# A change to a kernel

A Trainium2 kernel in raw Bass. Each change is traced through the code before it is run; then its result is given, and at the end why.

## The inputs

From the reference program:

~~~python
kernel_name = 'mk_recurrent_d2_jaxref_r8_09fd78'
~~~

The reference program's inputs, by name, type and shape:

~~~text
L0_attn_x: float32 [8, 256, 256]
L0_attn_Wq: float32 [256, 256]
L0_attn_Wk: float32 [256, 64]
L0_attn_Wv: float32 [256, 64]
L0_attn_Wo: float32 [256, 256]
L0_ffn_norm_w: float32 [256]
L0_ffn_gate_w: float32 [16, 256]
L0_ffn_gate_b: float32 [16]
L0_ffn_w1: float32 [16, 512, 256]
L0_ffn_b1: float32 [16, 512]
L0_ffn_w2: float32 [16, 256, 256]
L0_ffn_b2: float32 [16, 256]
L1_attn_wq: float32 [256, 256]
L1_attn_wk: float32 [256, 256]
L1_attn_wv: float32 [256, 256]
L1_attn_wo: float32 [256, 256]
L1_ffn_wq_gate: int32 [704, 256]
L1_ffn_s_gate: float32 [704]
L1_ffn_wq_up: int32 [704, 256]
L1_ffn_s_up: float32 [704]
L1_ffn_wq_down: int32 [256, 704]
L1_ffn_s_down: float32 [256]
~~~

## The kernel

This version passes the check below. Parts that the changes do not touch are left out, as marked.

~~~python
from contextlib import ExitStack
import numpy as np
import concourse.bass as bass
from concourse import mybir
ALU = mybir.AluOpType
ACT = mybir.ActivationFunctionType
AX = mybir.AxisListType
F32 = mybir.dt.float32
F32R = mybir.dt.float32r
BF16 = mybir.dt.bfloat16
F16 = mybir.dt.float16
I32 = mybir.dt.int32
U32 = mybir.dt.uint32
P = 128
B, T, D = 8, 256, 256
QT = T // P
KC = D // P
NT = B * QT
H0, G0, HD0 = 32, 8, 8
H1, HD1 = 16, 16
E, TOPK, I = 16, 4, 256
BLOCKS = NT * TOPK + E - 1
BPB = 12
HID = 704
HC = (HID + P - 1) // P
ROWS = [min(P, HID - c * P) for c in range(HC)]
EPS = 1e-5
BIG = float(2.0 ** 100)
ALPHA, LIMIT = 1.702, 7.0
NOT_A_LOGIT = -3.0e38
CHOSEN = 3.0e38
def build(nc, a, out):
    t_rows = nc.dram_tensor("normed_rows", [NT * P, D], F32).ap()
    y_rows = nc.dram_tensor("expert_rows", [BLOCKS * P, D], F32).ap()
    s_rows = nc.dram_tensor("attention_rows", [(NT + QT) * P, D], F32).ap()
    with ExitStack() as ctx:
        def sb(name, shape, dt=F32):
            return ctx.enter_context(nc.sbuf_tensor(name, shape, dt))
# ... lines 39 to 42 left out
        m["ident_bf"] = sb("ident_bf", [P, P], BF16)
        m["row_mask"] = sb("row_mask", [P, P], BF16)
# ... lines 45 to 69 left out
        m["ring"] = ctx.enter_context(nc.psum_tensor("ring", [P, 4 * 512], F32))
        m["bank"] = [m["ring"][:, i * 512:(i + 1) * 512] for i in range(4)]
        m["bank"] += [ctx.enter_context(nc.psum_tensor(f"bank{i}", [P, 512], F32)) for i in range(4, 8)]
        s1 = sems(nc, ctx, LAYER1_SEMS + LAYER1_COUNTS)
        s1["s_stored"] = ctx.enter_context(nc.semaphore("s_stored"))
        layer0(nc, a, m, t_rows, y_rows, s_rows, s1)
        layer1(nc, a, m, y_rows, s_rows, out, s1)
def sems(nc, ctx, names):
    return {n: ctx.enter_context(nc.semaphore(n)) for n in names}
class Chain:
    def __init__(self, eng, sem, base=0):
        self.eng, self.sem, self.base, self.n = eng, sem, base, 0
    def then(self, ins):
        self.n += 1
        ins.then_inc(self.sem, 1)
        return ins
    def wait(self):
        self.eng.wait_ge(self.sem, self.base + self.n)
    def link(self, ins):
        self.then(ins)
        self.wait()
# ... lines 91 to 103 left out
def layer1_tiles(m):
    parts, at, spare = {}, 0, m["w2"][:].rearrange("p k n -> p (k n)")
    for name, columns in (("v", QT * H1 * 32), ("s_gate", HC), ("s_up", HC), ("s_both", HC), ("s_down", D)):
        parts[name] = spare[:, at:at + columns]
        at += columns
    assert at <= spare.shape[1]
    parts["kT"] = m["kT_qT"][:].rearrange("p c j t -> p j c t")
    parts["v"] = parts["v"].rearrange("p (i h d) -> p i h d", i=QT, d=32)
    return parts
# ... lines 113 to 118 left out
HEAD_STEPS = QT * (TOPK + 2 + 2) + 3 + 11
RSQRT_STEPS = 11
def rsqrt(nc, c, v, y, w):
    c.link(nc.vector.tensor_single_scalar(w.bitcast(I32), v.bitcast(I32), 1, ALU.logical_shift_right))
    c.link(nc.vector.tensor_scalar(y.bitcast(I32), w.bitcast(I32), -1.0, float(0x5F3759DF), ALU.mult, ALU.add))
    for _ in range(3):
        c.link(nc.vector.tensor_tensor(w, y, y, ALU.mult))
        c.link(nc.vector.scalar_tensor_tensor(out=w, in0=w, scalar=-0.5, in1=v, op0=ALU.mult, op1=ALU.mult))
        c.link(nc.vector.scalar_tensor_tensor(out=y, in0=w, scalar=1.5, in1=y, op0=ALU.add, op1=ALU.mult))
CONSTS = 21
CH = 4
CHUNKS = NT
def weave(attention, other, steps):
    tick, attending, beside = 0, True, True
    while attending or beside:
        if attending:
            attending = next(attention, "end") != "end"
        for _ in range(steps.get(tick, 0) if attending else 1):
            beside = beside and next(other, "end") != "end"
        tick += 1
def batches(eng, batch):
    batch(0, 0, 0, 0)
    with eng.Fori(1, B - 1) as b:
        batch(b, b * BPB - BPB, b * (BPB // 2) - BPB // 2, BPB)
    done = (B - 2) * BPB
    batch(B - 1, done, done // 2, BLOCKS - done)
def layer0(nc, a, m, t_rows, y_rows, s_rows, s1):
    x, mr, bank = m["x"], m["mean_rstd"], m["bank"]
    C, MISC, HB, TB, YB = bank[2:4], bank[4], bank[5], bank[6], bank[7]
    RING = bank[0:4]
    PAIR = [m["ring"][:, 1024 * n:1024 * n + 1024] for n in range(2)]
    HJ = H0 // 4
    QKV = D + 2 * G0 * HD0
    ROT = D + G0 * HD0
    ROW_FILLS, KEY_PAIRS = 3 * HJ, 3 * G0 // 2
    HALF = KEY_PAIRS // 2
    HEAD_TICKS, TAIL_TICKS = 4, 8
    EXPERTS_AT = {1: 1, 2: 1, 4: 1, 7: 2, 9: 1, 11: 1, 13: 2, 15: 1, 17: 1, 19: 2, 21: 1, 23: 1, 25: 2, 27: 1, 28: 1,
                  29: 4, 33: 2, 36: 1, 39: 1, 41: 2, 43: 1, 45: 1, 48: 2, 51: 1, 54: 1, 57: 2, 60: 1,
                  61: 1, 62: 2, 63: 1, 64: 1, 65: 2, 66: 2, 68: 1, 69: 1}
    LAST_AT = {**{t: n for t, n in EXPERTS_AT.items() if t <= 29}, 31: 1, 33: 2, 34: 1, 36: 1, 38: 1, 40: 1,
               41: 1, 57: 1, 60: 1, 63: 1, 66: 1}
    ROUTE_AT = {0: 1, 1: 1, 2: 2, 3: 2, 4: 1, 6: 1, 8: 1, 10: 1, 33: 1, 40: 1, 45: 1, 46: 1, 56: 1, 61: 1, 65: 1, 70: 1}
    with ExitStack() as ctx:
        def sb(name, shape, dt=F32):
            return ctx.enter_context(nc.sbuf_tensor(name, shape, dt))
# ... lines 165 to 176 left out
        x_in = [ctx.enter_context(nc.semaphore(f"x_in{c}")) for c in range(NT // CH)]
# ... lines 178 to 184 left out
        def carve(n, dt=None):
            part = spare[:, taken[0]:taken[0] + n]
            taken[0] += n
            assert taken[0] <= spare.shape[1]
            return part if dt is None else part.bitcast(dt)
# ... lines 190 to 233 left out
        before, ones = carve(P // 2, BF16), carve(P // 2, BF16)
# ... lines 235 to 239 left out
        place_of = work[:, 5, P:P + P // 2].bitcast(F16).rearrange("p (w n k) -> p w n k", w=2, n=NT)
        reached = work[0:BLOCKS, 5, P + P // 2:P + P // 2 + E]
        expert_no = work[0:BLOCKS, 5, P + P // 2 + E:P + P // 2 + E + 1]
        lanes = [part.bitcast(F16).rearrange("p (k l) -> p k l", k=TOPK)
                 for part in (rows_in[:, 0, :], rows_in[:, 1, :], work[:, 0, :], work[:, 6, :])]
        numbers = work[:, 2:5, :].rearrange("p n i -> p (n i)")[:, 0:2 * TOPK * BLOCKS].bitcast(F16).rearrange(
            "p (u k l) -> p u k l", u=4, k=TOPK)
        xv = a["x"].rearrange("b (i p) d -> p (b i) d", p=P)
        def starting(head, attention):
            yield from head
            yield from attention
        ROUTE_STEPS = 2 + 2 * (B // 2) + 3 + CHUNKS // 4 + 1
        block = ctx.enter_context(nc.Block())
        @block.sync
        def _(sp):
# ... lines 255 to 260 left out
            constants = [(m["ident"][:], a["ident"]), (gate_w, a["gate_w"].rearrange("(c p) e -> p c e", p=P)),
# ... lines 262 to 264 left out
                         (w_o[:], a["wo0"].rearrange("(c p) n -> p c n", p=P)), (cos[:], a["cos"]), (sin[:], a["sin"]),
                         (m["ident_bf"][:], a["ident_bf"]), (m["row_mask"][:], a["row_mask"])]
            constants += [(b12[32 * part:32 * part + E, :], a["b12"]) for part in range(3)]
            constants += [(before, a["before"]), (multiples, a["multiples"]),
# ... lines 269 to 275 left out
            def routing():
                for w in range(2):
                    for b in range(B // 2 * w, B // 2 * w + B // 2):
                        n = b * QT
                        sp.wait_ge(s["t_made"], n + QT)
                        sp.dma_start(t_rows.rearrange("(i p) d -> p i d", p=P)[:, n:n + QT, :],
                                     t[:, n:n + QT, :]).then_inc(stored[b % 2], 16)
                    yield
                sp.wait_ge(s["shaped"], 1)
                for _ in range(ROUTE_STEPS - 2):
                    yield
            def head():
                for _ in range(HEAD_TICKS):
                    yield
            coming, full = layer1_data(m), HID // P
            def batch(b, first, pairs, blocks):
                last = blocks == BLOCKS - (B - 2) * BPB
                def attention():
                    for _ in range(29):
                        yield
                    sp.wait_ge(s["max_rows"], 1 + 2 * b + 2)
                    for h in range(2):
                        for w in range(4):
# ... lines 299 to 304 left out
                    if last:
                        sp.wait_ge(s["key_scores"], 1 + KEY_PAIRS * B)
                        sp.wait_ge(s["beyond_set"], 2)
                        for w in range(1, 4):
                            sp.dma_start(m["shift"][32 * w:32 * w + 1].rearrange("p n j t -> p (n j) t").bitcast(F32),
                                         beyond[32 * w:32 * w + 1, :].bitcast(F32).unsqueeze(1).broadcast_to([1, 8, 3 * P])
                                         ).then_inc(s1["shift_whole"], 16)
                    for _ in range(TAIL_TICKS - 1):
# ... lines 313 to 317 left out
                def load_layer1():
                    sp.wait_ge(s["hidden"], 1 + BLOCKS)
                    columns = "(c p) n -> p c n"
                    for dst, src in ((coming["raw_gate"], a["w_gate"].rearrange(columns, p=P)),
# ... lines 322 to 330 left out
                def experts():
                    for k in range(blocks + 1 if blocks else 0):
                        if k < blocks:
                            yield
                        if k >= 1:
                            if last and k == blocks - 1:
                                load_layer1()
                            yield
# ... lines 339 to 345 left out
                    if last:
                        sp.wait_ge(s["y_psum"], 1 + BLOCKS)
                        for name in ("s_gate", "s_up"):
                            sp.dma_start(tiles1[name][:, 0:full], a[name]).then_inc(s1["scales_in"], 16)
# ... lines 350 to 364 left out
            sp.wait_ge(s1["shift_whole"], 16 * 3)
            sp.wait_ge(s["y_stored"], 1 + 16 * BLOCKS)
            for u in range(2):
                sp.wait_ge(stored[u], 16 * (B // 2))
        @block.gpsimd
        def _(pool):
            def gather(n, u):
                nc.gpsimd.tensor_copy(rows_no[:, u:u + 1], m["block_tokens"][:, bass.ds(n, 1)]).then_inc(s["picked"], 1)
                pool.wait_ge(s["picked"], 1 + 2 * n + 2)
                nc.gpsimd.tensor_tensor(carrier[:, 1:2], carrier[:, 0:1], carrier[:, 0:1], ALU.add).then_inc(s["picked"], 1)
                nc.gpsimd.indirect_dma_start(rows_in[:, u, :], None, t_rows,
                                             bass.IndirectOffsetOnAxis(rows_no[:, u:u + 1], 0)).then_inc(gathered[u], 16)
# ... lines 377 to 404 left out
            def layer1_rows(i):
                if i == 0:
                    pool.wait_ge(gathered[0], 16 * ((BLOCKS + 1) // 2))
                    pool.wait_ge(gathered[1], 16 * (BLOCKS // 2))
                    pool.wait_ge(s["y_stored"], 1 + 16 * BLOCKS)
                for k in range(TOPK):
                    pool.indirect_dma_start(coming["rows"][:, i * TOPK + k, :], None, y_rows,
                                            bass.IndirectOffsetOnAxis(m["slots"][:, i, k:k + 1], 0)).then_inc(first_rows[i], 16)
# ... lines 413 to 426 left out
            def head():
                for _ in range(HEAD_TICKS):
                    yield
            def batch(b, first, pairs, blocks):
                last = blocks == BLOCKS - (B - 2) * BPB
                ahead = 0 if last else 3
                def attention():
# ... lines 434 to 436 left out
                    for q in range(KEY_PAIRS):
                        gp, u = q // 3 % 2, q % 3
                        if u >= 1 and not (last and q >= HALF):
                            pool.wait_ge(s["probs"], 1 + KEY_PAIRS * b + q + 1)
                            n = 1 + 2 * (q // 3) + u - 1
# ... lines 442 to 449 left out
                        yield
                        if q % HALF == HALF - 1:
                            for _ in range(4):
                                yield
                    for _ in range(TAIL_TICKS):
                        yield
                def experts():
                    def gather_ahead(k):
                        if k + 2 < blocks + ahead:
                            pool.wait_ge(s["rows_turned"], 1 + (first + k) + 1)
                            pool.wait_ge(gathered[k % 2], 16 * (pairs + k // 2 + 1))
                            gather(first + k + 2, k % 2)
# ... lines 462 to 472 left out
                    if last:
# ... lines 474 to 477 left out
                        yield
                        pool.wait_ge(s["y_psum"], 1 + BLOCKS)
                        pool.memset(tiles1["v"], 0.0).then_inc(s1["tiles_cleared"], 1)
                        pool.wait_ge(s1["tiles_cleared"], 1)
# ... lines 482 to 494 left out
        def _(pe):
            pe.wait_ge(s["consts_in"], 16 * CONSTS)
            def routing():
                def turn(pair):
                    for u in range(2):
                        pe.wait_ge(s["t_made"], 4 * pair + 2 * u + 2)
                        for k in range(KC):
                            for i in range(QT):
                                ins = pe.transpose((HB, TB)[u][:, (k * QT + i) * P:(k * QT + i + 1) * P],
                                                   t[:, (2 * pair + u) * QT + i, k * P:(k + 1) * P], m["ident"][:])
                        ins.then_inc(s["t_turned"], 1)
                def score(pair):
                    for u in range(2):
                        b = 2 * pair + u
                        pe.wait_ge(s["t_cols"], b + 1)
                        for i in range(QT):
                            for k in range(KC):
                                n = b * QT + i
                                ins = pe.matmul(YB[:, n * E:n * E + E], tT[:, u, k, i * P:(i + 1) * P],
                                                gate_w[:, k, :], start=(k == 0), stop=(k == KC - 1))
                        ins.then_inc(s["logit_psum"], 1)
# ... lines 516 to 523 left out
                pe.wait_ge(s["mask_bf"], 1)
                pe.matmul(HB[:, 0:NT * E], before, mk_bf, start=True, stop=True)
                for n in range(1, NT):
                    pe.matmul(HB[:, n * E:NT * E], ones, mk_bf[:, 0:(NT - n) * E],
                              start=False, stop=True, skip_group_check=True)
                for n in range(NT):
                    ins = pe.matmul(TB[:, 0:E], ones, mk_bf[:, n * E:(n + 1) * E], start=(n == 0), stop=(n == NT - 1))
                ins.then_inc(s["counted"], 1)
                yield
                yield
                yield
                pe.wait_ge(s["experts_found"], 2)
                pe.transpose(TB[0:1, 0:BLOCKS], expert_no, m["ident"][0:BLOCKS, 0:BLOCKS]).then_inc(s["experts_turned"], 1)
                for c in range(CHUNKS):
                    pe.wait_ge(s["lanes_made"], c + 1)
                    pe.wait_ge(s["numbers_made"], c + 1)
                    for k in range(TOPK):
                        ins = pe.matmul(YB[:, 0:BLOCKS], lanes[c % 4][:, k, :], numbers[:, c % 4, k, :],
                                        start=(c == 0 and k == 0), stop=(c == CHUNKS - 1 and k == TOPK - 1))
                    ins.then_inc(s["onehot_used"], 1)
                    if c % 4 == 3 and c < CHUNKS - 1:
                        yield
                pe.wait_ge(s["experts_turned"], 1)
                pe.wait_ge(s["experts_known"], 1)
                turn_rows(0, 0, 0)
                yield
            def turn_rows(first, pairs, k):
                n = first + k
                pe.wait_ge(gathered[k % 2], 16 * (pairs + k // 2 + 1))
                pe.wait_ge(s["rows_cols"], 1 + n)
                for c in range(KC):
                    ins = pe.transpose(TB[:, c * P:(c + 1) * P], rows_in[:, k % 2, c * P:(c + 1) * P], m["ident"][:])
                ins.then_inc(s["rows_turned"], 1)
            def turn_xn(b):
                pe.wait_ge(s["xn_made"], 1 + QT * b + QT)
                for k in range(KC):
                    for i in range(QT):
                        ins = pe.transpose(RING[0][:, (k * QT + i) * P:(k * QT + i + 1) * P],
                                           xn[:, i, k * P:(k + 1) * P], m["ident"][:])
                ins.then_inc(s["xn_turned"], 1)
            def project(b):
                pe.wait_ge(s["xn_cols"], 1 + b + 1)
                pe.wait_ge(s["ctx_out"], 1 + 2 * b)
                for i in range(QT):
                    for k in range(KC):
                        ins = pe.matmul(C[i][:, 0:QKV], xnT[:, k, i * P:(i + 1) * P], w_qkv[:, k, :],
                                        start=(k == 0), stop=(k == KC - 1))
                    ins.then_inc(s["qkv_psum"], 1)
            def head():
                yield
                turn_xn(0)
                yield
                project(0)
                yield
                yield
            def batch(b, first, pairs, blocks):
                last = blocks == BLOCKS - (B - 2) * BPB
                def attention():
                    pe.wait_ge(s["probs"], 1 + KEY_PAIRS * b)
                    for f in range(4):
                        if f == 0:
                            pe.wait_ge(s["stacked"], 1 + 2 * b + 2)
                        for c in range(2):
                            for i in range(QT):
                                ins = pe.transpose(RING[f][:, (c * QT + i) * P:(c * QT + i + 1) * P],
                                                   qs[:, i, (2 * f + c) * P:(2 * f + c + 1) * P], m["ident"][:])
                        ins.then_inc(s["q_turned"], 1)
                        yield
                    pe.wait_ge(s["s_made"], 1 + b)
                    for h in range(2):
                        for i in range(QT):
                            ins = pe.transpose(MISC[:, (h * QT + i) * P:(h * QT + i + 1) * P],
                                               ks[:, i, h * P:(h + 1) * P], m["ident"][:])
                    ins.then_inc(s["k_turned"], 1)
                    yield
                    pe.wait_ge(s["k_cols"], 1 + 4 * b + 4)
                    pe.wait_ge(s["q_cols"], 1 + 4 * b + 4)
                    for f in range(ROW_FILLS):
                        hj, u = f // 3, f % 3
                        if f >= 4:
                            pe.wait_ge(s["row_max"], 1 + ROW_FILLS * b + f - 3)
                        o = RING[f % 4]
                        if u == 0:
                            pe.matmul(o[:], qT[:, hj, 0:P], kT[:, hj // 4, :, 0:P], start=True, stop=False)
                            ins = pe.matmul(o[:], m["ident_bf"][:], m["row_mask"][:].unsqueeze(1).broadcast_to([P, 4, P]),
                                            start=False, stop=True)
                        else:
                            pe.matmul(o[:], qT[:, hj, P:T], kT[:, hj // 4, 2 * u - 2:2 * u, :], start=True, stop=False)
                            ins = pe.matmul(o[:].rearrange("p (g t) -> p g t", g=2)[:, :, P:T], m["ident_bf"][:],
                                            m["row_mask"][:].unsqueeze(1).broadcast_to([P, 2, P]), start=False, stop=True)
                        ins.then_inc(s["row_scores"], 1)
                        yield
                    pe.wait_ge(s["row_max"], 1 + ROW_FILLS * b + ROW_FILLS)
                    for i in range(QT):
                        ins = pe.transpose(MISC[0:H0, i * P:(i + 1) * P], nmax[:, i, :], m["ident"][:])
                    ins.then_inc(s["max_turned"], 1)
                    yield
                    def context(h):
                        pe.wait_ge(s["probs" if last and h == 1 else "masked"], 1 + KEY_PAIRS * b + HALF * h + HALF)
                        for w in range(4):
                            pe.matmul(C[0][32 * w:32 * w + 32, :], v[:, 0, 4 * h + w, :], p0[:, w, :, 0:P],
                                      start=True, stop=True)
                        for w in range(4):
                            pe.matmul(C[1][32 * w:32 * w + 32, :], v[:, 0, 4 * h + w, :], p0[:, w, :, P:T],
                                      start=True, stop=False)
                        for w in range(4):
                            ins = pe.matmul(C[1][32 * w:32 * w + 32, :], v[:, 1, 4 * h + w, :], p1[:, w, :, :],
                                            start=False, stop=True)
                        ins.then_inc(s["ctx_psum"], 1)
                    def turn_context(n):
                        pe.wait_ge(s["ctx_out"], 1 + 2 * b + n // 2 + 1)
                        if n == 0:
                            pe.wait_ge(s["max_rows"], 1 + 2 * b + 2)
                        else:
                            pe.wait_ge(s["ctx_norm"], 1 + 4 * b + n)
                        for j in range(4):
                            ins = pe.transpose(MISC[:, j * P:(j + 1) * P], ctx_sb[:, n % 2, j * P:(j + 1) * P], m["ident"][:])
                        ins.then_inc(s["ctx_turned"], 1)
                    if blocks == 0:
                        pe.wait_ge(s["shaped"], 1)
                    for q in range(KEY_PAIRS):
                        h, gp, u = q // HALF, q // 3 % 2, q % 3
                        if u == 0:
                            pe.wait_ge(shift_in[q // 3], 1 + 32 * (b + 1))
                        if q == HALF + 2:
                            pe.wait_ge(s["ctx_out"], 1 + 2 * b + 1)
                        elif q >= 2:
                            pe.wait_ge(s["probs"], 1 + KEY_PAIRS * b + (q if q == HALF + 1 else q - 1))
                        slot = q % 2 if q <= HALF else (q + 1) % 2
                        rows = [slice(32 * w, 32 * w + 32) for w in (2 * gp, 2 * gp + 1)]
                        for n, r in enumerate(rows):
                            w, o = 2 * gp + n, RING[2 * slot + n]
                            if u < 2:
                                pe.matmul(o[:], kT[r, h, w, 0:P], qT[r, 4 * h + 2 * u:4 * h + 2 * u + 2, :],
                                          start=True, stop=False)
                            else:
                                pe.matmul(o[:], kT[r, h, w, P:T], qT[r, 4 * h:4 * h + 4, P:T],
                                          start=True, stop=False)
                        for n, r in enumerate(rows):
                            o = RING[2 * slot + n]
                            moving = m["shift"][r, h, 2 * u:2 * u + 2, 0:T] if u < 2 else m["shift"][r, h, :, T:3 * P]
                            masks = last and h == 1
                            ins = pe.matmul(o[:], m["ones_at"][r, :], moving, start=False, stop=not masks)
                            if masks:
                                o = o[:].rearrange("p (j q) -> p j q", j=2 if u < 2 else 4)[:, :, 0:P]
                                ins = pe.matmul(o, m["row_mask"][:], m["ident_bf"][:].unsqueeze(1).broadcast_to(
                                    [P, o.shape[1], P]), start=False, stop=True)
                        ins.then_inc(s["key_scores"], 1)
                        yield
                        if q == HALF:
                            context(0)
                        if q == HALF + 2:
                            turn_context(0)
                        if q == HALF + 4:
                            turn_context(1)
                        yield
                        if q % HALF == HALF - 1:
                            for _ in range(4):
                                yield
                    context(1)
                    yield
                    if not last:
                        turn_xn(b + 1)
                    yield
                    turn_context(2)
                    yield
                    if not last:
                        project(b + 1)
                    turn_context(3)
                    yield
                    yield
                    pe.wait_ge(s["ctx_norm"], 1 + 4 * b + 4)
                    for r in range(QT):
                        for i in range(QT):
                            ins = pe.matmul(MISC[:, r * D:(r + 1) * D], cx[:, i, r * P:(r + 1) * P], w_o[:, i, :],
                                            start=(i == 0), stop=(i == QT - 1))
                    ins.then_inc(s["s_psum"], 1)
                    yield
                    yield
                def experts():
                    for k in range(blocks + 1 if blocks else 0):
                        n = first + k
                        if k < blocks:
                            if k == 0:
                                pe.wait_ge(s["experts_in"], 16 * (2 * KC + 1))
                                pe.wait_ge(s["parts"], 3)
                                pe.wait_ge(s["experts_known"], 1)
                            e = pe.value_load(m["block_expert"][0:1, bass.ds(n, 1)], min_val=0, max_val=E - 1)
                            expert[k % 2] = e
                            pe.wait_ge(s["rows_cols"], 1 + n + 1)
                            pe.wait_ge(s["lin_in"], 1 + n)
                            pe.matmul(HB[:], pick[:, bass.ds(e * P, P)], bias[:, 0:2 * I], start=True, stop=False)
                            for c in range(KC):
                                ins = pe.matmul(HB[:], rowsT[:, c * P:(c + 1) * P], w1[:, c, bass.ds(e * 2 * I, 2 * I)],
                                                start=False, stop=(c == KC - 1))
                            ins.then_inc(s["hidden"], 1)
# ... lines 720 to 747 left out
        def _(act):
# ... lines 749 to 756 left out
            def routing():
# ... lines 758 to 762 left out
                for pair in range(B // 2):
                    yield
                    for u in range(2):
                        act.wait_ge(s["t_turned"], 2 * pair + u + 1)
                        if pair:
                            act.wait_ge(s["logit_psum"], 2 * (pair - 1) + u + 1)
                        act.activation(tT[:, u].rearrange("p k t -> p (k t)"), (HB, TB)[u][:], ACT.Copy).then_inc(s["t_cols"], 1)
                    yield
                yield
# ... lines 772 to 789 left out
            def copy_rows(n):
                act.wait_ge(s["rows_turned"], 1 + n + 1)
                act.wait_ge(s["hidden"], 1 + n)
                act.activation(rowsT, TB[:, 0:KC * P], ACT.Copy).then_inc(s["rows_cols"], 1)
            def copy_xn(b):
                act.wait_ge(s["xn_turned"], 1 + b + 1)
                act.activation(xnT[:].rearrange("p k t -> p (k t)"), RING[0], ACT.Copy).then_inc(s["xn_cols"], 1)
            def head():
                yield
                copy_xn(0)
                yield
                yield
                yield
            def batch(b, first, pairs, blocks):
                last = blocks == BLOCKS - (B - 2) * BPB
                def attention():
                    for f in range(4):
# ... lines 807 to 813 left out
                    for g in range(2):
                        r = slice(32 * g, 32 * g + 32)
                        act.activation(kT[r, :, g, :], MISC[r, :].rearrange("p (h t) -> p h t", h=2),
                                       ACT.Copy).then_inc(s["k_cols"], 1)
                    yield
                    for _ in range(ROW_FILLS + 1):
                        yield
                    for q in range(KEY_PAIRS):
                        gp, u = q // 3 % 2, q % 3
                        act.wait_ge(s["key_scores"], 1 + KEY_PAIRS * b + q + 1)
                        if q == HALF:
                            act.wait_ge(s["ctx_psum"], 1 + 2 * b + 1)
                        if q == HALF and blocks == 0:
                            act.wait_ge(s["placed"], 1)
                        slot = q % 2 if q <= HALF else (q + 1) % 2
                        if u < 2:
                            dst = p0[:, 2 * gp:2 * gp + 2, 2 * u:2 * u + 2, :].rearrange("p g j q -> p g (j q)")
# ... lines 831 to 834 left out
                        yield
                        if q == HALF:
                            evacuate(0)
                        yield
                        if q % HALF == HALF - 1:
                            for _ in range(4):
                                yield
# ... lines 842 to 852 left out
                    act.wait_ge(s["s_stored"], 1 + 16 * b)
                    act.activation(s_sb[:].rearrange("p i d -> p (i d)"), MISC[:], ACT.Copy).then_inc(s["s_made"], 1)
                    yield
                def evacuate(h):
                    act.wait_ge(s["ctx_psum"], 1 + 2 * b + h + 1)
                    act.wait_ge(s["ctx_turned"], 1 + 4 * b + 2 * h)
                    act.activation(ctx_sb[:].rearrange("p i n -> p (i n)"), PAIR[1], ACT.Copy).then_inc(s["ctx_out"], 1)
                def experts():
                    for k in range(blocks + 1 if blocks else 0):
# ... lines 862 to 876 left out
                        if k >= 1:
                            act.wait_ge(s["y_psum"], 1 + n)
                            act.wait_ge(s["y_stored"], 1 + 16 * (n - 1))
                            act.activation(y, YB[:, 0:D], ACT.Copy).then_inc(s["y_made"], 1)
                            if last and k >= blocks - 1:
                                act.wait_ge(s["y_made"], 1 + n)
                                act.dma_start(y_rows[(n - 1) * P:n * P, :], y).then_inc(s["y_stored"], 16)
# ... lines 884 to 902 left out
        def _(dve):
            V = nc.vector
            def softmax():
                V.tensor_tensor(scratch, m["logits"][:, :, 0:E], m["top"][:, :, 0:1].broadcast_to([P, NT, E]),
                                ALU.subtract).then_inc(s["exp_in"], 1)
            def gates():
                c = Chain(dve, s["gate_steps"])
                dve.wait_ge(s["exp_out"], 1)
                c.link(V.tensor_tensor(gates_of, scratch, m["chosen"][:], ALU.mult))
                c.link(V.tensor_reduce(sums[:], gates_of, AX.X, ALU.add))
                c.link(V.reciprocal(sums[:], sums[:]))
                c.link(V.tensor_tensor(gates_of, gates_of, sums[:].unsqueeze(2).broadcast_to([P, NT, E]), ALU.mult))
                for k in range(TOPK):
                    c.link(V.tensor_tensor(scratch, where[:], best[:, :, k:k + 1].broadcast_to([P, NT, E]), ALU.is_equal))
                    c.link(V.tensor_tensor(scratch, scratch, gates_of, ALU.mult))
                    c.link(V.tensor_reduce(m["gates"][:, :, k], scratch, AX.X, ALU.add))
# ... lines 919 to 937 left out
            def layer1_weights():
                dve.wait_ge(s["layer1_weights"], 16 * 6)
                full = HID // P
                for dst, src in ((coming["w_gate"], coming["raw_gate"]), (coming["w_up"], coming["raw_up"]),
                                 (coming["w_down"][:, 0:full, :], coming["raw_down"][:, 0:full, :]),
                                 (coming["w_down"][0:ROWS[-1], full, :], coming["raw_down"][0:ROWS[-1], full, :])):
                    V.tensor_scalar(dst, src, -128.0, None, ALU.add)
# ... lines 945 to 992 left out
            def choose():
                dve.wait_ge(s["logit_psum"], B)
                c.link(dve.tensor_tensor(lg[:, :, 0:E], YB[:, 0:NT * E].rearrange("p (i e) -> p i e", e=E),
                                         gate_b.unsqueeze(1).broadcast_to([P, NT, E]), ALU.add))
                for n in range(NT):
                    c.then(dve.max(top[:, n, :], lg[:, n, 0:E]))
# ... lines 999 to 1005 left out
            def place():
                dve.wait_ge(s["counted"], 1)
                c.link(dve.tensor_tensor(cmp, TB[:, 0:E].unsqueeze(2).broadcast_to([P, E, NT]),
                                         multiples.unsqueeze(1).broadcast_to([P, E, NT]), ALU.is_gt))
                c.link(dve.tensor_reduce(need, cmp, AX.X, ALU.add))
                c.link(dve.tensor_tensor(cmp, need.unsqueeze(1).broadcast_to([P, E, E]), upto, ALU.mult))
                c.link(dve.tensor_reduce(end[:], cmp, AX.X, ALU.add))
                c.link(dve.tensor_tensor(start, end[:], need, ALU.subtract))
                c.link(dve.tensor_scalar(start, start, float(P), 1.0, ALU.mult, ALU.add))
                c.link(dve.tensor_tensor(where[:], HB[:, 0:NT * E].rearrange("p (n e) -> p n e", e=E), start.unsqueeze(1).broadcast_to([P, NT, E]), ALU.add))
                c.link(dve.tensor_tensor(where[:], where[:], mk[:], ALU.mult))
                for n in range(NT):
# ... lines 1018 to 1028 left out
            def routing():
# ... lines 1030 to 1056 left out
                dve.wait_ge(s["onehot_used"], CHUNKS)
                V.tensor_copy(m["block_tokens"][:], YB[:, 0:BLOCKS]).then_inc(s["blocks_known"], 1)
                yield
            c = Chain(dve, s["vec"])
            find_stats()
            TURNS, STEPS = 5 * QT, 5 * QT + 4
            def make_xn(b):
                dve.wait_ge(s["xn_turned"], 1 + b)
                for i in range(QT):
                    n = b * QT + i
                    V.tensor_scalar(xn[:, i, :], x[:, bass.ds(n, 1), :].rearrange("p o d -> p (o d)"),
                                    mr[:, 0, bass.ds(n, 1)], mr[:, 1, bass.ds(n, 1)],
                                    ALU.subtract, ALU.mult).then_inc(s["xn_made"], 1)
# ... lines 1070 to 1098 left out
            def head():
                c = Chain(dve, s["norm_steps"], 1)
                make_xn(0)
                yield
                yield
                rotate(c, 0, 0, True)
                stack(c, 0, 0)
                yield
                rotate(c, 0, 1, True)
                stack(c, 0, 1)
                assert c.n == TURNS, c.n
                yield
            def batch(b, first, pairs, blocks):
                c = Chain(dve, s["norm_steps"], 1 + TURNS + b * STEPS)
                def normalise(n):
                    h, i = n // 2, n % 2
                    dve.wait_ge(s["ctx_turned"], 1 + 4 * b + n + 1)
                    o = MISC[:].rearrange("p (j g r) -> p j g r", j=4, g=4)
                    c.link(V.reciprocal(rec[:], o[:, :, :, HD0]))
                    dst = cx[:, i, h * P:(h + 1) * P].rearrange("p (g j d) -> p j g d", g=4, j=4)
                    V.tensor_tensor(dst, o[:, :, :, 0:HD0], rec[:].unsqueeze(3).broadcast_to([P, 4, 4, HD0]),
                                    ALU.mult).then_inc(s["ctx_norm"], 1)
                last = blocks == BLOCKS - (B - 2) * BPB
                def attention():
# ... lines 1123 to 1125 left out
                    for g in range(2, 4):
                        r = slice(32 * g, 32 * g + 32)
                        V.tensor_copy(kT[r, :, g, :], MISC[r, :].rearrange("p (h t) -> p h t", h=2)).then_inc(s["k_cols"], 1)
                    yield
                    for f in range(ROW_FILLS):
# ... lines 1131 to 1139 left out
                        V.tensor_reduce(dst, src, AX.X, ALU.max, negate=True).then_inc(s["row_max"], 1)
                        yield
                    dve.wait_ge(s["max_turned"], 1 + b + 1)
                    for sent in shift_in:
                        dve.wait_ge(sent, 1 + 32 * b)
                    V.tensor_copy(nmaxT[:, 0:T], MISC[0:H0, 0:T]).then_inc(s["max_rows"], 1)
                    V.tensor_copy(nmaxT[:, T:], MISC[0:H0, P:T]).then_inc(s["max_rows"], 1)
                    yield
                    for q in range(KEY_PAIRS):
# ... lines 1149 to 1177 left out
                def experts():
                    for k in range(blocks + 1 if blocks else 0):
                        n = first + k
                        if k < blocks:
                            dve.wait_ge(s["hidden"], 1 + n + 1)
                            dve.wait_ge(s["acted"], 1 + n)
                            V.tensor_scalar(gate, HB[:, 0:I], LIMIT, 0.5, ALU.min, ALU.mult).then_inc(s["gate_in"], 1)
                            V.tensor_scalar(lin, HB[:, I:2 * I], LIMIT, -LIMIT, ALU.min, ALU.max).then_inc(s["lin_in"], 1)
                            yield
                        if k >= 1:
                            if last and k == blocks:
                                dve.wait_ge(s["acted"], 1 + BLOCKS)
                                softmax()
                            yield
                        if k < blocks:
# ... lines 1193 to 1196 left out
                            dve.wait_ge(s["mid"], 1 + n + 1)
                            dve.wait_ge(s["lin_in"], 1 + n + 1)
                            V.scalar_tensor_tensor(out=actd, in0=lin, scalar=1.0, in1=actd,
                                                   op0=ALU.add, op1=ALU.mult).then_inc(s["acted"], 1)
# ... lines 1201 to 1224 left out
def beside(attention, head, at):
    for tick, _ in enumerate(attention):
        if tick in at:
            next(head, None)
        yield
    assert next(head, None) is None
def layer1(nc, a, m, y_rows, s_rows, out, s):
    x, mr, bank = m["x"], m["mean_rstd"], m["bank"]
    S, C, MISC, HIDDEN, DOWN = bank[0:2], bank[2:4], bank[4], bank[5:7], bank[7]
    RING = bank[0:4]
    PAIRS, GROUPS = H1 // 2, H1 // 4
    HEAD_AT = {28: 0, 32: 1, 35: 2, 38: 3}
    FFN_AT = {3: 1, 4: 2, 5: 1, 13: 2, 17: 1, 20: 1, 22: 1, 24: 1, 26: 3, 39: 1, 43: 1, 44: 2, 45: 1}
    ROW_FILLS, KEY_FILLS = GROUPS + PAIRS, 3 * GROUPS
    CHOICES = QT * TOPK
    with ExitStack() as ctx:
        def sb(name, shape, dt=F32):
            return ctx.enter_context(nc.sbuf_tensor(name, shape, dt))
# ... lines 1243 to 1272 left out
        HEAD = HEAD_STEPS
# ... lines 1274 to 1278 left out
            def next_rows(b):
                sp.wait_ge(s["x_made"], 1 + QT * b + QT)
                sp.dma_start(s0[:], sv[:, bass.ds(b * QT + QT, QT), :]).then_inc(s["s_in"], 16)
            def batch(b, last):
                def attention():
                    def send_shift(g):
                        sp.wait_ge(s["key_scores1"], 1 + KEY_FILLS * b + 3 * max(g - 1, 0))
                        if g == 0:
                            sp.wait_ge(s["max_rows1"], 1 + 2 * b + 2)
                        sp.dma_start(m["shift"][0:1, g % 2, :, :].bitcast(F32),
                                     nmaxT[4 * g:4 * g + 4, :].bitcast(F32)).then_inc(shift_in[g % 2], 16)
# ... lines 1290 to 1335 left out
            def gather_rows(b, first):
                nc.gpsimd.tensor_copy(rows_no[:], m["slots"][:, bass.ds(b * QT, QT), :].rearrange("p i k -> p (i k)")
                                      ).then_inc(s["picked1"], 1)
                pool.wait_ge(s["picked1"], 1 + 1 + CHOICES * (b - 1) + (b - 1) + 1)
                for c in range(CHOICES):
                    if c >= 4 or c >= 1 and not first:
                        pace(c, b)
                    nc.gpsimd.tensor_tensor(ready[:, 1 + c:2 + c], ready[:, 0:1], ready[:, 0:1],
                                            ALU.add).then_inc(s["picked1"], 1)
                    nc.gpsimd.indirect_dma_start(rows[:, c, :], None, y_rows,
                                                 bass.IndirectOffsetOnAxis(rows_no[:, c:c + 1], 0)).then_inc(s["rows_in1"], 16)
                pool.wait_ge(s["rows_in1"], 16 * CHOICES * b)
# ... lines 1348 to 1420 left out
                    def context(g):
                        pe.wait_ge(s["probs1"], 1 + KEY_FILLS * b + 3 * g + 3)
                        if g >= 2:
                            pe.wait_ge(s["ctx_out1"], 1 + GROUPS * b + g - 1)
                        for j in range(4):
                            o, h = C[g % 2][32 * j:32 * j + 32, :], 4 * g + j
                            pe.matmul(o[:, 0:T], v[:, 0, h, :], p0[:, g % 2, j, :], start=True, stop=False)
                            ins = pe.matmul(o[:, P:T], v[:, 1, h, :], p1[:, g % 2, j, :], start=False, stop=True)
                        ins.then_inc(s["ctx_psum1"], 1)
                    def turn_context(g):
                        pe.wait_ge(s["ctx_out1"], 1 + GROUPS * b + g + 1)
                        if g == 0:
                            pe.wait_ge(s["max_rows1"], 1 + 2 * b + 2)
                        else:
                            pe.wait_ge(s["ctx_norm1"], 1 + GROUPS * b + g)
                        for i in range(QT):
                            ins = pe.transpose(MISC[:, i * P:(i + 1) * P], ctx_sb[:, g % 2, i * P:(i + 1) * P], m["ident"][:])
                        ins.then_inc(s["ctx_turned1"], 1)
# ... lines 1439 to 1519 left out
        def _(act):
            def head(b):
                yield
                for i in range(QT):
                    act.wait_ge(s["f_made"], 1 + QT * b + i + 1)
                    act.activation(ft[:, i, :], f[:, i, :], ACT.Tanh, scale=0.5).then_inc(s["f_tanh"], 1)
                yield
            def batch(b, last):
                def attention():
                    yield
                    yield
                    act.wait_ge(s["xn_turned1"], 1 + b + 1)
                    act.activation(xnT[:].rearrange("p k t -> p (k t)"), MISC[:], ACT.Copy).then_inc(s["xn_cols1"], 1)
                    yield
                    act.wait_ge(s["v_psum"], 1 + b + 1)
# ... lines 1535 to 1560 left out
                    def evacuate(g):
                        act.wait_ge(s["ctx_psum1"], 1 + GROUPS * b + g + 1)
                        act.wait_ge(s["ctx_turned1"], 1 + GROUPS * b + max(g - 1, 0))
                        act.activation(ctx_sb[:, g % 2, :], C[g % 2][:, 0:T], ACT.Copy).then_inc(s["ctx_out1"], 1)
# ... lines 1565 to 1580 left out
                    act.wait_ge(s["cx_turned"], 1 + b + 1)
                    act.activation(cxT[:].rearrange("p k t -> p (k t)"), MISC[:], ACT.Copy).then_inc(s["cx_cols"], 1)
                    yield
                    act.wait_ge(s["s_psum1"], 1 + b + 1)
                    act.wait_ge(s["out_mid"], 1 + 2 * QT * b)
                    act.activation(s1[:].rearrange("p i d -> p (i d)"), MISC[:], ACT.Copy).then_inc(s["s_made1"], 1)
                    yield
                    for i in range(QT):
# ... lines 1589 to 1611 left out
        def _(dve):
            V = nc.vector
            STEPS = 2 + GROUPS
            def head(b):
                c = Chain(dve, s["head_steps"], 1 + b * HEAD)
                xs = [x[:, bass.ds(b * QT + i, 1), :].rearrange("p o d -> p (o d)") for i in range(QT)]
                dve.wait_ge(s["rows_in1"], 16 * CHOICES * b)
                for i in range(QT):
                    n = b * QT + i
                    c.then(V.tensor_scalar(f[:, i, :], xs[i], mr[:, 0, bass.ds(n, 1)], mr[:, 1, bass.ds(n, 1)],
                                           ALU.subtract, ALU.mult))
                for k in range(TOPK):
                    c.wait()
                    for i in range(QT):
                        ins = V.scalar_tensor_tensor(out=f[:, i, :], in0=rows[:, i * TOPK + k, :],
                                                     scalar=m["gates"][:, bass.ds(b * QT + i, 1), k], in1=f[:, i, :],
                                                     op0=ALU.mult, op1=ALU.add)
                        if k < TOPK - 1:
                            c.then(ins)
                        else:
                            ins.then_inc(s["f_made"], 1)
                yield
                dve.wait_ge(s["s_in"], 1 + 16 * (b + 1))
                for i in range(QT):
                    dve.wait_ge(s["f_tanh"], 1 + QT * b + i + 1)
                    c.then(V.scalar_tensor_tensor(out=ft[:, i, :], in0=ft[:, i, :], scalar=1.0, in1=f[:, i, :],
                                                  op0=ALU.add, op1=ALU.mult))
                c.wait()
                for i in range(QT):
                    c.then(V.scalar_tensor_tensor(out=ft[:, i, :], in0=ft[:, i, :], scalar=0.5, in1=s0[:, i, :],
                                                  op0=ALU.mult, op1=ALU.mult))
                c.wait()
                for i in range(QT):
                    V.tensor_tensor(xs[i], xs[i], ft[:, i, :], ALU.add).then_inc(s["x_made"], 1)
                yield
                dve.wait_ge(s["x_made"], 1 + QT * b + QT)
                c.then(V.memset(carrier[:, 0:1], 0.0))
                for i in range(QT):
                    c.then(V.bn_stats(stats[:, i, :], xs[i]))
                c.wait()
                c.then(V.memset(carrier[:, 1:2], 0.0))
                for i in range(QT):
                    c.then(V.bn_aggr(mv[:, :, i], stats[:, i, :]))
                c.wait()
                c.link(V.tensor_scalar(ve[:], mv[:, 1, :], EPS, None, ALU.add))
                yield
                rsqrt(nc, c, ve[:], mv[:, 1, :], w2[:])
                dve.wait_ge(s["xn_turned1"], 1 + b)
                for i in range(QT):
                    V.tensor_scalar(xn[:, i, :], xs[i], mv[:, 0, i:i + 1], mv[:, 1, i:i + 1],
                                    ALU.subtract, ALU.mult).then_inc(s["xn_made1"], 1)
                assert c.n == HEAD, c.n
            def batch(b, last):
                c = Chain(dve, s["steps1"], 1 + b * STEPS)
                xs = [x[:, bass.ds(b * QT + i, 1), :].rearrange("p o d -> p (o d)") for i in range(QT)]
                def normalise(g):
                    dve.wait_ge(s["ctx_turned1"], 1 + GROUPS * b + g + 1)
                    o = MISC[:, 0:T].rearrange("p (i j r) -> p i j r", i=QT, j=4)
                    c.link(V.reciprocal(rec[:], o[:, :, :, HD1]))
                    V.tensor_tensor(cx[:, :, 64 * g:64 * g + 64].rearrange("p i (j d) -> p i j d", j=4), o[:, :, :, 0:HD1],
                                    rec[:].unsqueeze(3).broadcast_to([P, QT, 4, HD1]), ALU.mult).then_inc(s["ctx_norm1"], 1)
                def attention():
                    for _ in range(4):
# ... lines 1675 to 1709 left out
                    for u in range(2):
                        dve.wait_ge(shift_in[u], 1 + 16 * (GROUPS // 2) * b)
                    V.tensor_copy(nmaxT[:, 0:T], MISC[0:H1, 0:T]).then_inc(s["max_rows1"], 1)
                    V.tensor_copy(nmaxT[:, T:], MISC[0:H1, P:T]).then_inc(s["max_rows1"], 1)
                    yield
                    for g in range(GROUPS):
# ... lines 1716 to 1745 left out
                def feed_forward():
                    yield
                    yield
                    for c_ in range(HC):
# ... lines 1750 to 1752 left out
                        HB = HIDDEN[c_ % 2]
# ... lines 1754 to 1832 left out
def kernel(**inputs):
# ... lines 1834 to 1837 left out
    for name, v in {**layout(inputs), **constants()}.items():
        v = np.ascontiguousarray(v)
        arrays[f"in_{name}"] = v
        a[name] = nc.dram_tensor(f"in_{name}", v.shape, mybir.dt.from_np(v.dtype), kind="ExternalInput").ap()
    out = nc.dram_tensor("out_x", [B, T, D], F32, kind="ExternalOutput").ap()
# ... lines 1843 to 1846 left out
~~~

## The check

Each version is built for the chip and then run in the instruction-level simulator with its race detector on. The run must end, and the outputs must be finite and agree with the reference within bounds. A version can fail by a data race, a semaphore race, a deadlock, NaN or inf, wrong values, a read of memory that it has not written, or a refusal by the build. The simulator fills memory that was never written with NaN and refuses most reads of bytes that still belong to an earlier tile. The race detector takes semaphore waits and drains, with what follows from them, as order. Queue order serves between TensorE's matmuls and transposes, except in the row-tile case below; on another engine it does not order a compute instruction's write after an earlier compute instruction's read, whatever the distance. It also counts as data races, when nothing orders them, two engines on one PSUM bank and 32-partition quadrant, reads included; two matmuls from different row tiles of one tiling mode into one bank and quadrant; and two Pool instructions in which different Q7 cores both read or both write the same 16 partitions, the cores being counted from each operand's start partition. A wait on an engine's compute instruction covers its earlier compute instructions. Most reads of SBUF or PSUM bytes last written under another tensor's name are refused, padding included.

## Change 1, to the kernel above

~~~diff
--- before.py
+++ after.py
@@ -569,6 +569,10 @@
                         ins = pe.matmul(C[i][:, 0:QKV], xnT[:, k, i * P:(i + 1) * P], w_qkv[:, k, :],
                                         start=(k == 0), stop=(k == KC - 1))
                     ins.then_inc(s["qkv_psum"], 1)
+            def keep_busy(o, n):
+                for _ in range(n):
+                    pe.matmul(o[:], m["ident_bf"][:], m["row_mask"][:].unsqueeze(1).broadcast_to([P, 4, P]),
+                              start=True, stop=True)
             def head():
                 yield
                 turn_xn(0)
@@ -612,6 +616,8 @@
                             ins = pe.matmul(o[:].rearrange("p (g t) -> p g t", g=2)[:, :, P:T], m["ident_bf"][:],
                                             m["row_mask"][:].unsqueeze(1).broadcast_to([P, 2, P]), start=False, stop=True)
                         ins.then_inc(s["row_scores"], 1)
+                        if blocks == 0:
+                            keep_busy(MISC, 2)
                         yield
                     pe.wait_ge(s["row_max"], 1 + ROW_FILLS * b + ROW_FILLS)
                     for i in range(QT):
@@ -669,6 +675,13 @@
                                 ins = pe.matmul(o, m["row_mask"][:], m["ident_bf"][:].unsqueeze(1).broadcast_to(
                                     [P, o.shape[1], P]), start=False, stop=True)
                         ins.then_inc(s["key_scores"], 1)
+                        if blocks == 0 and q < HALF:
+                            if q == 0:
+                                pe.wait_ge(s["max_rows"], 1 + 2)
+                            keep_busy(MISC, 2)
+                        if last and q >= HALF - 1:
+                            pe.wait_ge(s["lin_in"], 1 + BLOCKS)
+                            keep_busy(HB, 2)
                         yield
                         if q == HALF:
                             context(0)
~~~

### Trace

1. Hunks in order.
 - Hunk 1 adds `keep_busy(o, n)` on PE: n matmuls of `ident_bf` against `row_mask` broadcast to [P, 4, P], start and stop both True, with no increment.
 - Hunk 2, in the row-score loop when `blocks == 0`: two such matmuls into `MISC` (bank 4) after each `row_scores` increment.
 - Hunk 3a, in the key loop when `blocks == 0 and q < HALF`: at q = 0 a wait `max_rows >= 3`, then two matmuls into `MISC` for each q.
 - Hunk 3b, when `last and q >= HALF - 1`: a wait `lin_in >= 1 + BLOCKS`, then two matmuls into `HB` (bank 5).

2. Constants. NT = 16, so BLOCKS = 64 + 15 = 79. HJ = 8, ROW_FILLS = 24, KEY_PAIRS = 12, HALF = 6. `batches` calls `batch(0, 0, 0, 0)`, the loop with 12 blocks, and the final one with 79 - 72 = 7. `last` compares with 7, so `blocks == 0` is batch 0 only and `last` is batch 7 only.

3. Operand legality. The stationary operand is [128, 128] bf16. The moving one is [128, 4, 128] bf16, 512 columns, and the output is 512 fp32, one whole 2 KiB bank. The passing code already issues the same pair with `o = RING[f % 4]`. `MISC` and `HB` come from `psum_tensor(f"bank{i}", [P, 512], F32)`, so `[:]` gives the same [128, 512] shape. Both operands are loaded through the `constants` list, and `pe.wait_ge(s["consts_in"], 16 * CONSTS)` precedes all PE work. No operand is unwritten.

4. Hunk 2, first trip: could ACT or DVE still be reading the turned keys in `MISC`? ACT copies partitions 0-63 (g = 0, 1) and DVE 64-127 (g = 2, 3), each incrementing `k_cols`: four in all. Before f = 0 stands `pe.wait_ge(s["k_cols"], 1 + 4 * b + 4)`, which is 5 in batch 0 with the base of 1. All four reads are complete, so the bank is free.

5. Hunk 2, middle and last trip. At f = 12 and f = 23 the DVE reads RING banks for `row_max`, not `MISC`; its reduce source is partly left out, but the `f >= 4` wait paces ring slots by it. The next user is PE's transpose of `nmax` into `MISC[0:H0, ...]`, issued after the last filler. The PSUM page of the Trainium skill says PSUM writes from TensorE land in issue order, so the transposes win. `ins.then_inc(s["max_turned"], 1)` sits on a later PE instruction, so DVE's wait covers the fillers.

6. Does the routing running beside batch 0 use bank 4? The printed routing writes `HB`, `TB` and `YB` only (`turn`, `score`, the counting, the one-hot matmuls). Parts of routing are left out on PE, ACT and DVE. The verdict keeps to the printed lines.

7. Hunk 3a: does the filler at q = 0 overwrite maxima not yet read? DVE does two copies out of `MISC[0:H0, ...]`, each incrementing `max_rows`, to 1 + 2 = 3. The new wait asks for 3, so both reads are done before the first filler.
 Can that wait hang? The copies need `max_turned` (PE, an earlier tick) and `shift_in >= 1`, which is the base. Moreover PE at q = 0 has already waited for `shift_in[0] >= 33`, which SP's DMA can only satisfy after its own `max_rows` wait. No new cycle.

8. Hunk 3a, q = 1 to 5. Nothing reads `MISC` between `max_rows` and `turn_context(0)`, which is issued at q = 8, rewrites all 512 columns and signals `ctx_turned` afterwards. DVE's `normalise` waits for that signal. ACT's copy of `MISC` into `s_sb` follows the attention-output matmuls near the end of the batch. The fillers stop at q = 5, so no reader meets them.
 The filler's start clears bank 4's `has_written` bits, but no group is open there: the output product begins with its own `start=(i == 0)`.

9. Row tiles: key-score matmuls use 32-row slices into RING banks, while the filler spans all rows and writes bank 4 or 5. The banks differ, so two row tiles never meet in one bank because of it. Nor does a filler fall inside an open RING group that it could clear: the zero region is only the filler's own bank.

10. Hunk 3b, the dangerous place: PE waits for DVE's `lin` of block 78, which itself needs PE's `hidden` of block 78. If the weave issues that hidden matmul later than the wait, the kernel hangs. Ticks of PE's attention: four for q turns (0-3), one for keys (4), 24 row fills (5-28), maxima (29), then q at 30 + 2q up to q = 5. So q = 5 falls on tick 40, before that tick's expert step.

11. Expert steps issued by `LAST_AT` up to tick 29: 1+1+1+2+1+1+2+1+1+2+1+1+2+1+1+4 = 23. Then tick 31 makes 24, 33 makes 26, 34 makes 27, 36 makes 28, 38 makes 29.
 How many steps per block? PE's yields are partly left out. The EXPERTS_AT total is 49, which fits 2 for k = 0, 4 for k = 1 to 11, 2 for k = 12 and one last step that ends the generator. Under that count k = 6 begins at step 2 + 20 + 1 = 23, tick 29. With three per block it would be step 19, tick 28. Either way hidden 78 is issued before tick 40, with eleven ticks of margin in the slower case.

12. Does DVE reach that `lin` without PE beyond tick 40? It waits for `hidden >= 80` and `acted >= 79`. The second comes from DVE's own earlier step. DVE attention work at ticks up to 31 needs `max_turned` and at most early key scores, all issued by PE before tick 40. Rows for block 78 need the gather and `rows_cols`, earlier still. `lin_in` goes from 1 by one per block, so after n = 78 it is exactly 80 = 1 + BLOCKS. The wait is reachable.

13. Other users of `HB` in batch 7. DVE reads it for `gate` and then `lin`; a wait on `lin` covers the earlier `gate`. The passing `hidden` matmul rewrites the bank under the same kind of wait, `lin_in >= 1 + n`. Where the activated rows are turned is left out (720-747); were it bank 5, the copy out must precede PE's last y matmul, which the step count places by tick 38, before the first filler.
 Any expert steps after tick 40 on PE would also be in the left-out lines. The printed SP and Pool parts of them touch SBUF and DMA, not bank 5.

14. After q = 11. `HIDDEN = bank[5:7]` in layer 1 reuses bank 5, but PE's writes there follow on PE's own queue, and readers wait on those later PE instructions. The seven repeated `lin_in` waits find the value already 80, and `lin_in` has no other printed incrementer, so no semaphore ambiguity appears.

15. Weighing. The riskiest new access is the `HB` filler at tick 40 with its wait for `lin_in`. It is closed by the tick count that puts hidden 78 at tick 29 or sooner, and by `.then_inc(s["lin_in"], 1)` on the final read. The `MISC` fillers are closed by `k_cols`, `max_rows` and the later `ctx_turned`. What remains is the left-out PE tail of the expert generator. The forecast is a pass.

Verdict before the run: it passes the check (chance of passing: 88 in 100).

### Result

The version passed the check. It also gave the right result on a Trainium2 chip.

## Why change 1 passed

A near version failed with a data race:

~~~text
PsumBankConflict: PSUM bank conflict (core 0): DVE READ(ring) and the earlier PE WRITE(ring) both use PSUM bank 2, partitions 0-31, and nothing orders them: the earlier instruction is PE instruction #112 and engine DVE is only synchronized with PE instructions through #102.
Prior Instruction I-1015 :  PE Matmult out=[dt.float32@ring_set+1024:[[2048, 128], [1, 512]]] in=[dt.bfloat16@row_mask_set:[[128, 128], [0, 4], [1, 128]], dt.bfloat16@ident_bf_set:[[128, 128], [1, 128]]] start_tensor_calc=True stop_tensor_calc=True tile_size=(128, 128) tile_position=(0, 0) 
[cut]
~~~

From that version to this one:

~~~diff
--- before.py
+++ after.py
@@ -618,5 +618,5 @@
                         ins.then_inc(s["row_scores"], 1)
                         if blocks == 0:
-                            keep_busy(C[f % 2], 2)
+                            keep_busy(MISC, 2)
                         yield
                     pe.wait_ge(s["row_max"], 1 + ROW_FILLS * b + ROW_FILLS)
@@ -677,5 +677,7 @@
                         ins.then_inc(s["key_scores"], 1)
                         if blocks == 0 and q < HALF:
-                            keep_busy(C[q % 2], 2)
+                            if q == 0:
+                                pe.wait_ge(s["max_rows"], 1 + 2)
+                            keep_busy(MISC, 2)
                         if last and q >= HALF - 1:
                             pe.wait_ge(s["lin_in"], 1 + BLOCKS)
~~~

The filler must land in a bank that no other engine is still reading. In the near version it wrote `C[f % 2]`, and `C` is `bank[2:4]`, which is also `RING[2]` and `RING[3]`. DVE's row-max reduction reads those banks.

The message names PE #112, a start-and-stop matmul of `row_mask` and `ident_bf` at `ring_set+1024`, which is bank 2, unordered with a DVE read of `ring`. Likely this is the filler after f = 4, against the reduction of f = 2. DVE knows PE only through #102. At f = 4 PE has waited only for `1 + ROW_FILLS * b + f - 3`, the first reduction, so nothing holds that filler back.

Here the fillers go to `MISC`, bank 4, outside the ring. Before the row loop, `k_cols` reaching 5 says that ACT and DVE have copied the turned keys. After it, DVE copies the maxima out of `MISC`, so the key loop's first filler follows the new wait `max_rows >= 1 + 2`. Both copies are then done, and the next printed use is `turn_context(0)` at q = 8, after the last filler at q = 5.

The deciding rule is the check's stated one: two engines on one bank and quadrant need an order. The PSUM page's collision rule agrees. For `HB`, `lin_in >= 1 + BLOCKS` covers the last printed DVE read.

The trace in hindsight. The forecast was right. Steps 4, 5, 7 and 8 decided it, by closing each reader of `MISC`; steps 10 to 12 showed that the `lin_in` wait can be met.

Step 14 is false in "The seven repeated `lin_in` waits find the value already 80": q = 5 to 11 gives seven waits in all, so six repeat, and the first may still have to block.

The other counts agree: 79 blocks, 7 in the last batch, q = 5 on tick 40, 23 expert steps by tick 29 and 29 by tick 38.

Steps 6, 11 and 13 rested on left-out lines: the routing's other users, the yields per block, and the bank where activated rows are turned. The simulator pass settles these for the check; the chip run separately gave the right result.

To carry over. When filler matmuls are added, resolve the output's alias to bank numbers and check that every other engine's last read of that bank is waited for. Where the wait depends on work that the same queue issues, count that the work is issued first.
